# A change to a kernel

A Trainium2 kernel in Tile. Each change is traced through the code before it is run; then its result is given, and at the end why.

## The inputs

From the reference program:

~~~python
kernel_name = 'mk_xattn_ffn_d2_seqx_r8_8b9961'
~~~

The reference program's inputs, by name, type and shape:

~~~text
x: float32 [32, 64, 512]
ctx_4096: float32 [32, 64, 512]
mask_1x1xSxS2_ff0: float32 [1, 1, 64, 64]
L0_xattn_Wq_w: float32 [512, 512]
L0_xattn_Wq_b: float32 [512]
L0_xattn_Wk_w: float32 [512, 512]
L0_xattn_Wk_b: float32 [512]
L0_xattn_fn_w: float32 [512]
L0_xattn_qn_w: float32 [512]
L0_xattn_kn_w: float32 [512]
L0_ffn_c1_w: float32 [16, 512]
L0_ffn_c2_w: float32 [1792, 16]
L0_ffn_w1: float32 [1792, 512]
L0_ffn_w2t: float32 [1792, 512]
L1_xattn_Wq: float32 [4096, 512]
L1_xattn_Wk: float32 [1024, 512]
L1_xattn_Wv: float32 [1024, 512]
L1_xattn_Wo: float32 [512, 4096]
L1_xattn_q_norm_w: float32 [128]
L1_xattn_k_norm_w: float32 [128]
L1_ffn_weight: float32 [512, 512]
L1_ffn_bias: float32 [512]
L1_ffn_centroids: float32 [64, 512]
L1_ffn_assignments: int32 [512]
~~~

## The kernel

This version passes the check below. Parts that the changes do not touch are left out, as marked.

~~~python
from contextlib import ExitStack
import concourse.bass as bass
import concourse.tile as tile
from concourse import mybir
from concourse.masks import make_identity
from concourse._compat import with_exitstack
F32 = mybir.dt.float32
I32 = mybir.dt.int32
AF = mybir.ActivationFunctionType
ALU = mybir.AluOpType
AX = mybir.AxisListType
PSUM = bass.MemoryType.PSUM
P = 128
B = 32
S = 64
D = 512
C = D // P
NT = B * S // P
INTER = 1792
QW = 448
BLK = 32
NBQ = QW // BLK
HC = INTER // 2 // P
RANK = 16
G = 8
J = 4
HD = 128
NCL = 64
# ... lines 29 to 54 left out
):
    nc = tc.nc
    const = ctx.enter_context(tc.tile_pool(name="const", bufs=1))
    small = ctx.enter_context(tc.tile_pool(name="small", bufs=4))
    xpool = ctx.enter_context(tc.tile_pool(name="xpool", bufs=1))
    ident = const.tile([P, P], F32, name="ident")
# ... lines 61 to 63 left out
    eps5 = const.tile([P, 1], F32, name="eps5")
# ... lines 65 to 68 left out
    nc.gpsimd.iota(
        down, pattern=[[-1, BLK]], base=BLK, channel_multiplier=0,
        allow_small_or_imprecise_dtypes=True,
    )
    XG = [xpool.tile([P, 4, D], F32, name=f"x_{i}", tag=f"x_{i}") for i in range(4)]
    X = [XG[t // 4][:, t % 4, :] for t in range(NT)]
    dram = ctx.enter_context(tc.tile_pool(name="dram", bufs=1, space=bass.MemoryType.DRAM))
    def ln_stats(mv, t):
        st = small.tile([P, 6], F32, name="st", tag="st")
# ... lines 78 to 81 left out
    def layernorm(xn, t):
        mv = small.tile([P, 2], F32, name="mv", tag="mv")
        ln_stats(mv, t)
        rs = small.tile([P, 1], F32, name="rs", tag="rs")
        nc.scalar.activation(rs, mv[:, 1:2], AF.Sqrt, bias=eps5)
        nc.vector.reciprocal(rs, rs)
        ln_apply(xn, t, mv[:, 0:1], rs)
    def four_sums(eng, s, w11, w12, w21, w22, right, steps=(0, 1, 2, 3)):
        if right:
            pairs = ((w12, w11), (w22, s[0]), (w22, w12), (w21, s[1]))
        else:
# ... lines 93 to 133 stand in the diff
    with ExitStack() as l0:
        w1pool = l0.enter_context(tc.tile_pool(name="ffnw1", bufs=1, side="right"))
        C1R = w1pool.tile([P, C, 4, 32], F32, name="C1R")
        C2R = w1pool.tile([P, QW], F32, name="C2R")
        nc.vector.memset(C1R, 0.0)
        def place(n):
            return w1pool.tile([P, 2, QW], F32, name=n, tag=n)
        W1 = [[place(f"w1_{u}_{k}") for k in range(4)] for u in range(2)]
        for u in range(2):
            s = [place(f"w1s_{u}_{k}") for k in range(3)]
            W1[u] += [s[0], s[1], W1[u][UNUSED[True]], s[2]]
        with ExitStack() as pa:
            wpool = pa.enter_context(tc.tile_pool(name="l0w", bufs=1))
            wk = pa.enter_context(tc.tile_pool(name="l0work", bufs=2))
            ps_t = pa.enter_context(tc.tile_pool(name="ps_t", bufs=3, space=PSUM))
            ps_m = pa.enter_context(tc.tile_pool(name="ps_m", bufs=3, space=PSUM))
# ... lines 150 to 175 left out
                ss = small.tile([P, 2], F32, name="ss", tag="ss")
# ... lines 177 to 184 left out
                xn = wk.tile([P, 2, D], F32, name="xn", tag="xn")
# ... lines 186 to 190 left out
                qT = wk.tile([P, 2, C, P], F32, name=f"qT_{i}", tag="qT")
                sq = small.tile([P, 4], F32, name="sq4", tag="sq4")
                xT = wk.tile([P, 2, C, P], F32, name="xT", tag="xT")
# ... lines 194 to 206 left out
                    pt = ps_t.tile([P, C, P], F32, name="pt", tag="pt")
# ... lines 208 to 223 left out
            def attend0(i, cn, rs, kb, qT, sq):
# ... lines 225 to 232 left out
                    kT = wk.tile([P, C, P], F32, name="kT", tag="kT")
# ... lines 234 to 244 left out
                nm = small.tile([P, 2], F32, name="nm", tag="nm")
                nc.vector.tensor_reduce(nm, s1, AX.X, ALU.max, negate=True)
                sm = small.tile([P, 2], F32, name="sm", tag="sm")
                for tt in range(2):
                    nc.scalar.activation(
                        s1[:, tt, :], s1[:, tt, :], AF.Exp,
                        bias=nm[:, tt : tt + 1], accum_out=sm[:, tt : tt + 1],
                    )
                nc.vector.reciprocal(sm, sm)
                pa_t = ps_t.tile([P, 2, P], F32, name="pa_t", tag="pt")
                for tt in range(2):
                    nc.tensor.transpose(pa_t[:, tt, :], s1[:, tt, :], ident)
                aT = wk.tile([P, 2, P], F32, name="aT", tag="aT")
                nc.scalar.copy(aT, pa_t)
                return sm, aT
            def add_values(i, cn, sm, aT):
                for tt in range(2):
                    po = ps_m.tile([P, D], F32, name="po", tag="pm")
# ... lines 263 to 268 stand in the diff
                nc.sync.dma_start(WK[:, c, :], wk0[:, c, :])
                if c == 0:
                    nc.sync.dma_start(colt, cols)
            cn = {0: load_context(0)}
            for c in range(C):
                nc.sync.dma_start(WQ[:, c, :], wq0[:, c, :])
            nc.sync.dma_start(bk, bk0.to_broadcast([P, D]))
            nc.sync.dma_start(bq, bq0.to_broadcast([P, D]))
            load_tokens(1)
            ct[1], cn[1] = load_turned(1), load_context(1)
            nc.sync.dma_start(fnb, fnw.to_broadcast([P, D]))
# ... lines 280 to 286 left out
            for i in range(NP + 2):
# ... lines 288 to 290 left out
                if i == 1:
                    for q in range(4):
                        nc.sync.dma_start(C1R[:, :, q, 0:RANK], c1)
                        nc.sync.dma_start(C2R[32 * q : 32 * q + RANK, :], c2[:, q * QW : (q + 1) * QW])
                if 1 <= i < 5:
                    u, kk = (i - 1) // 2, (i - 1) % 2
                    for n in range(2):
                        nc.sync.dma_start(
                            W1[u][2 * kk + n],
                            w1[:, 2 * kk : 2 * kk + 2, (2 * u + n) * QW : (2 * u + n + 1) * QW],
                        )
# ... lines 302 to 307 stand in the diff
                    held[i] = (rs, *done)
                if i + 1 < NP:
                    ready = norm(i + 1, cn[i + 1])
                if 2 <= i:
# ... lines 312 to 314 left out
        with ExitStack() as pb:
            wk = pb.enter_context(tc.tile_pool(name="ffnwork", bufs=2, reuse_waits="tile"))
            gpool = pb.enter_context(tc.tile_pool(name="ffng", bufs=1, reuse_waits="tile"))
            w2pool = pb.enter_context(
                tc.tile_pool(name="ffnw2", bufs=1, side="right", reuse_waits="tile")
            )
            ps_p = pb.enter_context(tc.tile_pool(name="ps_p", bufs=4, space=PSUM, reuse_waits="tile"))
            ps_t = pb.enter_context(tc.tile_pool(name="ps_t1", bufs=2, space=PSUM, reuse_waits="tile"))
            ps_i = pb.enter_context(tc.tile_pool(name="ps_i", bufs=1, space=PSUM, reuse_waits="tile"))
# ... lines 324 to 331 left out
            def prep(p):
                xT = wk.tile([P, C, 2 * P], F32, name=f"xT2_{p}", tag="xT2")
# ... lines 334 to 354 left out
            def chosen(z, u):
                es = []
                for m in range(2):
# ... lines 358 to 377 left out
                    turned = nc.gpsimd.tensor_tensor(e, e, down_b, ALU.mult)
# ... lines 379 to 384 left out
            def front(xq, e, u):
                g = [gpool.tile([P, 2, QW], F32, name="g", tag="g", bufs=3) for m in range(2)]
                def mm(i, ps, first):
                    for c in range(2):
                        nc.tensor.matmul(
                            ps, xq[LEFT[i]][:, c, :], W1[u][RIGHT[i]][:, c, :],
                            start=first and c == 0, stop=c == 1, skip_group_check=True,
                        )
                def keep(n, ps):
                    h = wk.tile([P, QW], F32, name=f"hk{n}", tag="hk", bufs=3)
                    nc.scalar.copy(h, ps)
                    return h
                def put(m, n, ps, kept):
                    if (m, n) == (1, 1):
                        ps = keep(3, ps)
                    if kept is not None:
# ... lines 401 to 407 stand in the diff
                    gT = gpool.tile([P, HC, P], F32, name="gT", tag=f"gT{m}{u}")
                    for a, n in ((0, 4), (4, HC - 4)):
                        pt = ps_t.tile([P, n, P], F32, name="ptg", tag="pt")
                        for k in range(n):
                            nc.tensor.transpose(pt[:, k, :], g[m][:, (a + k) * P : (a + k + 1) * P], ident)
                        nc.scalar.copy(gT[:, a : a + n, :], pt)
                    gq[2 * m + u] = gT
            def back(p, gq):
                s = [gpool.tile([P, HC, P], F32, name=f"gs{k}", tag=f"gs{k}") for k in range(3)]
                q = gq + [s[0], s[1], gq[UNUSED[False]], s[2]]
                four_sums(nc.gpsimd, q[4:], *gq, False)
                def mm(i, ps, first):
                    for c in range(HC):
                        nc.tensor.matmul(
                            ps, q[LEFT[i]][:, c, :], W2[RIGHT[i]][:, c, :],
                            start=first and c == 0, stop=c == HC - 1, skip_group_check=True,
                        )
                def add(m, n, ps):
                    xq = X[2 * p + m][:, 256 * n : 256 * n + 256]
# ... lines 427 to 435 stand in the diff
            e, first = chosen(z, 0)
            xq = sums(xT)
            last = None
            for p in range(NP):
                if last is not None:
                    turn(last[1], last[0], 1)
                g = front(xq, e, 0)
                e, after = chosen(z, 1)
                if p == 0:
                    for steps, ins in (((0, 1), first), ((2, 3), after)):
                        with tc.issue_after(ins.ins):
                            four_sums(nc.gpsimd, W2[4:], *W2[:4], True, steps)
                if p + 1 < NP:
                    xT, z = prep(p + 1)
                if last is not None:
                    back(p - 1, last[0])
# ... lines 452 to 454 left out
                if p + 1 < NP:
                    e, _ = chosen(z, 0)
                g = front(xq, e_now, 1)
                if p + 1 < NP:
                    xq = sums(xT)
                last = (gq, g)
# ... lines 461 to 539 stand in the diff
            v = ct.rearrange("p (h c) (t a k) -> p a h c t k", h=2, a=2, k=P)
            q = [v[:, a, h].rearrange("p c t k -> p t c k") for a in range(2) for h in range(2)]
            s = [cpool.tile([P, 2, 2, P], F32, name=f"sc_{T}_{k}", tag=f"sc_{k}") for k in range(4)]
# ... lines 543 to 631 stand in the diff
            mx = small.tile([P, 2, 8], F32, name="mx", tag="mx")
            nc.vector.tensor_reduce(mx[:, 0, :], pr, AX.X, ALU.max)
            nc.gpsimd.tensor_tensor(
                pr, pr, mx[:, 0, :, None].to_broadcast([P, 8, S]), ALU.subtract
            )
            nc.scalar.activation(pr, pr, AF.Exp)
            nc.vector.tensor_reduce(mx[:, 1, :], pr, AX.X, ALU.add)
            nc.vector.reciprocal(mx[:, 1, :], mx[:, 1, :])
            nc.gpsimd.tensor_tensor(
# ... lines 641 to 693 stand in the diff
            nc.scalar.activation(e, pl, AF.Exp, bias=nm[:, 0:1], scale=10.0, accum_out=nm[:, 1:2])
# ... lines 695 to 772 stand in the diff
    import concourse.bacc as bacc
    from concourse.bass_utils import run_bass_kernel_spmd
    a = {k: np.asarray(v) for k, v in inputs.items()}
    def rows(w):
        return w.T.reshape(-1, P, w.shape[0]).transpose(1, 0, 2)
    def by_chunk(v):
        return v.reshape(-1, P).T
    xf = a["x"].reshape(B * S, D)
    ctx = a["ctx_4096"].reshape(B * S, D)
    kv = np.concatenate(
# ... lines 783 to 814 left out
    arrays, args = {}, []
    for name, v in laid.items():
        v = np.ascontiguousarray(v)
        arrays[f"in_{name}"] = v
        args.append(
            nc.dram_tensor(f"in_{name}", v.shape, mybir.dt.from_np(v.dtype), kind="ExternalInput").ap()
# ... lines 821 to 826 left out
~~~

## The check

Each version is built for the chip and then run in the instruction-level simulator with its race detector on. The run must end, and the outputs must be finite and agree with the reference within bounds. A version can fail by a data race, a semaphore race, a deadlock, NaN or inf, wrong values, a read of memory that it has not written, or a refusal by the build. The simulator fills memory that was never written with NaN and refuses most reads of bytes that still belong to an earlier tile. Tile gives a tile its slot at its first write; tiles of one tag take their slots in the order in which the code first writes them, while other ready work may be reordered; a deadlock over slots is found when the kernel is built.

## Change 1, to the kernel above

~~~diff
--- before.py
+++ after.py
@@ -93,41 +93,61 @@
             pairs = ((w21, w22), (s[0], w11), (w11, w21), (w12, s[1]))
         for k in steps:
             op = ALU.add if k == 0 and not right else ALU.subtract
-            eng.tensor_tensor(s[k], *pairs[k], op)
+            ins = eng.tensor_tensor(s[k], *pairs[k], op)
+        return ins.ins
     ORDER = (1, 5, 6, 2, 7, 3, 4)
     UNUSED = {False: 2, True: 1}
     LEFT = {1: 0, 2: 1, 3: 7, 4: 3, 5: 4, 6: 5, 7: 6}
     RIGHT = {1: 0, 2: 2, 3: 3, 4: 7, 5: 4, 6: 5, 7: 6}
     def winograd(bank, mm, keep, put):
-        b1 = bank()
+        b1 = bank(0)
         mm(1, b1, True)
         e1 = keep(0, b1)
-        b2 = bank()
+        yield
+        b2 = bank(1)
         mm(5, b2, True)
         e5 = keep(1, b2)
+        yield
         mm(6, b1, False)
         u2 = keep(2, b1)
-        b3 = bank()
+        yield
+        b3 = bank(2)
         mm(2, b3, True)
         put(0, 0, b3, e1)
+        yield
         mm(7, b1, False)
         put(1, 1, b1, e5)
+        yield
         mm(3, b2, False)
         put(0, 1, b2, u2)
+        yield
         mm(4, b1, False)
         put(1, 0, b1, None)
-    def q_quarter(g, k):
-        return wq1[g][:, 2 * (k % 2) : 2 * (k % 2) + 2, 256 * (k // 2) : 256 * (k // 2) + 256]
+        yield
+    def together(*parts):
+        for _ in zip(*parts):
+            pass
+    Q_AT = {o: i for i, o in enumerate((1, 6, 7, 4, 5, 2, 3))}
+    O_AT = {o: i for i, o in enumerate((1, 2, 7, 4, 5, 6, 3))}
+    PARTS = (slice(0, 4), slice(4, 7))
+    Q_FINE = {n: i for i, n in enumerate((1, 7, 2, 4, 5, 6, 3))}
+    Q_HALVES = [dram.tile([P, 7, 7, P], F32, name=f"wqs_{g}", tag=f"wqs_{g}") for g in range(G)]
+    O_HALVES = [
+        [
+            [
+                dram.tile([P, p.stop - p.start, P], F32, name=f"wos_{g}_{n}_{k}", tag=f"wos_{g}_{n}_{k}")
+                for k, p in enumerate(PARTS)
+            ]
+            for n in range(8)
+        ]
+        for g in range(G)
+    ]
     def kv_quarter(p, k):
         return wkv1[2 * p + k % 2][:, 2 * (k // 2) : 2 * (k // 2) + 2, :]
-    def o_quarter(g, k):
-        return wo1[g][:, 2 * (k // 2) : 2 * (k // 2) + 2, 256 * (k % 2) : 256 * (k % 2) + 256]
-    def kept(name, n):
-        return [
-            [dram.tile([P, 2, 256], F32, name=f"{name}_{g}_{k}", tag=f"{name}_{g}_{k}") for k in range(4)]
-            for g in range(n)
-        ]
-    WQS, WKS, WOS = kept("wqs", G), kept("wks", G // 2), kept("wos", G)
+    WKS = [
+        [dram.tile([P, 2, 256], F32, name=f"wks_{g}_{k}", tag=f"wks_{g}_{k}") for k in range(4)]
+        for g in range(G // 2)
+    ]
     def transposed(ps, src):
         for c in range(C):
             nc.tensor.transpose(ps[:, c, :], src[:, c * P : (c + 1) * P], ident)
@@ -263,6 +283,24 @@
                     nc.tensor.matmul(po, aT[:, tt, :], cn[:, tt, :], start=True, stop=True)
                     xt = X[2 * i + tt]
                     nc.vector.scalar_tensor_tensor(xt, po, sm[:, tt : tt + 1], xt, ALU.mult, ALU.add)
+            def query_weights(g):
+                w = wpool.tile([P, 7, 7, P], F32, name=f"wprep_{g}", tag="wprep")
+                for o, r, c in ((1, 0, 0), (2, 0, 1), (7, 1, 0), (4, 1, 1)):
+                    for k in range(2):
+                        nc.sync.dma_start(
+                            w[:, 2 * k : 2 * k + 2, Q_AT[o], :],
+                            wq1[g][:, 2 * c + k, 256 * (1 - r) : 256 * (1 - r) + 256].rearrange(
+                                "p (r x) -> p r x", x=P
+                            ),
+                        )
+                four_sums(
+                    nc.gpsimd, [w[:, 0:4, Q_AT[o], :] for o in (5, 6, 7, 3)],
+                    *(w[:, 0:4, Q_AT[o], :] for o in (1, 2, 7, 4)), False,
+                )
+                n = [w[:, Q_FINE[i]] for i in range(1, 8)]
+                four_sums(nc.gpsimd, [n[4], n[5], n[6], n[2]], n[0], n[1], n[6], n[3], False)
+                for i in ORDER:
+                    nc.sync.dma_start(Q_HALVES[g][:, Q_FINE[i]], n[i - 1])
             load_tokens(0)
             ct = {0: load_turned(0)}
             for c in range(C):
@@ -302,6 +340,8 @@
                 if i in (4, 6):
                     w = W1[(i - 4) // 2]
                     four_sums(nc.gpsimd, w[4:], *w[:4], True)
+                if 1 <= i <= G:
+                    query_weights(i - 1)
                 if i < NP:
                     xn, rs = ready
                     done = project(i, ct.pop(i), xn, rs)
@@ -401,7 +441,7 @@
                         nc.vector.tensor_add(kept, ps, kept)
                         ps = kept
                     nc.vector.scalar_tensor_tensor(g[m][:, n, :], ps, 0.0, e[m][:, n], ALU.max, ALU.mult)
-                winograd(lambda: ps_p.tile([P, QW], F32, name="ph", tag="pp"), mm, keep, put)
+                together(winograd(lambda k: ps_p.tile([P, QW], F32, name="ph", tag="pp"), mm, keep, put))
                 return [t.rearrange("p n c -> p (n c)") for t in g]
             def turn(g, gq, u):
                 for m in range(2):
@@ -427,9 +467,11 @@
                     nc.vector.tensor_add(xq, xq, ps)
                 def keep(n, ps):
                     add(*((0, 0), (1, 1), (0, 1))[n], ps)
-                winograd(
-                    lambda: ps_p.tile([P, 256], F32, name="po", tag="pp"), mm, keep,
-                    lambda m, n, ps, kept: add(m, n, ps),
+                together(
+                    winograd(
+                        lambda k: ps_p.tile([P, 256], F32, name="po", tag="pp"), mm, keep,
+                        lambda m, n, ps, kept: add(m, n, ps),
+                    )
                 )
             NP = NT // 2
             xT, z = prep(0)
@@ -461,79 +503,119 @@
             turn(last[1], last[0], 1)
             back(NP - 1, last[0])
     with ExitStack() as pc:
-        weights = ExitStack()
+        weights = pc.enter_context(ExitStack())
         wst = weights.enter_context(tc.tile_pool(name="l1w", bufs=1, side="right", reuse_waits="tile"))
-        cpool = pc.enter_context(tc.tile_pool(name="l1ctx", bufs=1, reuse_waits="tile"))
-        lpool = pc.enter_context(tc.tile_pool(name="l1ffn", bufs=1, reuse_waits="tile"))
-        wk = pc.enter_context(tc.tile_pool(name="l1work", bufs=2, reuse_waits="tile"))
-        ps_j = pc.enter_context(tc.tile_pool(name="ps_j", bufs=3, space=PSUM, reuse_waits="tile"))
-        ps_c = pc.enter_context(tc.tile_pool(name="ps_c", bufs=1, space=PSUM, reuse_waits="tile"))
-        ps_v = pc.enter_context(tc.tile_pool(name="ps_v", bufs=1, space=PSUM, reuse_waits="tile"))
-        ps_1 = pc.enter_context(tc.tile_pool(name="ps_1", bufs=2, space=PSUM, reuse_waits="tile"))
-        msk = wk.tile([P, S], F32, name="msk", bufs=1)
+        tokens_pool = pc.enter_context(ExitStack())
+        cpool = tokens_pool.enter_context(
+            tc.tile_pool(name="l1ctx", bufs=1, side="right", reuse_waits="tile")
+        )
+        wk = pc.enter_context(tc.tile_pool(name="l1work", bufs=1, reuse_waits="tile"))
+        ps = pc.enter_context(tc.tile_pool(name="ps_l1", bufs=1, space=PSUM, reuse_waits="tile"))
+        msk = wk.tile([P, S], F32, name="msk")
         nc.sync.dma_start(msk[0:S, :], mask)
         nc.sync.dma_start(msk[S:P, :], mask)
         msk_b = msk[:, None, :].to_broadcast([P, 8, S])
-        wkc = wk.tile([P, 1], F32, name="wkc", bufs=1)
+        wkc = wk.tile([P, 1], F32, name="wkc")
         nc.vector.tensor_mul(wkc, colt[:, 12:13], colt[:, 13:14])
         nc.vector.tensor_scalar(wkc, wkc, float(HD) ** -0.5, None, ALU.mult)
-        ones32 = wk.tile([P, 32], F32, name="ones32", bufs=1)
+        ones32 = wk.tile([P, 32], F32, name="ones32")
         nc.vector.memset(ones32, 1.0)
-        WD = lpool.tile([P, C, D], F32, name="WD")
-        CE = lpool.tile([P, C, NCL], F32, name="CE")
-        bdb = lpool.tile([P, D], F32, name="bdb")
-        hits = lpool.tile([P, NCL], F32, name="hits")
-        nc.vector.memset(hits, 0.0)
-        asg = lpool.tile([NCL, D], F32, name="asg")
-        asg_i = lpool.tile([NCL, D], I32, name="asg_i")
-        row = lpool.tile([NCL, 1], F32, name="row")
-        nc.gpsimd.iota(
-            row, pattern=[[0, 1]], base=0, channel_multiplier=1, allow_small_or_imprecise_dtypes=True
-        )
-        YD = [dram.tile([P, D], F32, name=f"yd_{t}", tag=f"yd_{t}") for t in range(12)]
-        def load_weights(w_in, sums, n, T, right, tag, bufs):
-            use = RIGHT if right else LEFT
+        Z = wk.tile([P, 7, 2, 2, P], F32, name="Z")
+        ZO = wk.tile([P, 7, 2, 2, P], F32, name="ZO")
+        def one_bank(shape, name):
+            return ps.tile(shape, F32, name=name, tag="p1", bufs=3)
+        turn_no = [0]
+        def banks(shape, part, both):
+            odd = turn_no[0] % 2
+            def bank(k):
+                if k == 2 and part == 1:
+                    return one_bank(shape, "b")
+                tag = "c2" if k == 2 else f"c{(k + odd) % 2}"
+                return ps.tile(shape, F32, name="b", tag=tag, bufs=1 if k == 2 else 2)
+            return bank
+        def stored(ins, last):
+            tc.add_manual_dep(
+                ins.ins, last.ins.name,
+                mybir.DependencyInfo(mybir.DependencyClass.Sync, mybir.DependencyReason.DATA),
+                reason="stored after its use",
+            )
+        def kv_weights(p, T):
             out = {
-                i: wst.tile([P, 2, 256], F32, name=f"{tag}_{n}_{i}", tag=tag, bufs=bufs) for i in ORDER
+                i: wst.tile([P, 2, 256], F32, name=f"wkv_{p}_{i}", tag="wA", bufs=12) for i in ORDER
             }
-            by = {use[i]: w for i, w in out.items()}
-            by[UNUSED[right]] = by[6]
+            by = {RIGHT[i]: w for i, w in out.items()}
+            by[UNUSED[True]] = by[6]
             if T == 0:
-                for k in (1, 0, 3, 2) if right else (2, 3, 0, 1):
-                    nc.sync.dma_start(by[k], w_in(n, k))
-                four_sums(nc.gpsimd, [by[k] for k in range(4, 8)], *(by[k] for k in range(4)), right)
-                for k in range(4):
-                    nc.sync.dma_start(sums[n][k], by[4 + k])
+                for k in (1, 0, 3, 2):
+                    nc.sync.dma_start(by[k], kv_quarter(p, k))
+                four_sums(nc.gpsimd, [by[k] for k in range(4, 8)], *(by[k] for k in range(4)), True)
             else:
                 for i in ORDER:
-                    k = use[i]
-                    nc.sync.dma_start(out[i], w_in(n, k) if k < 4 else sums[n][k - 4])
+                    k = RIGHT[i]
+                    nc.sync.dma_start(out[i], kv_quarter(p, k) if k < 4 else WKS[p][k - 4])
             return out
-        def bank():
-            return ps_j.tile([P, 2, 256], F32, name="b", tag="pj")
-        def products(out, lhs, rhs, first):
-            for h in range(2):
-                for c in range(2):
-                    nc.tensor.matmul(
-                        out[:, h, :], lhs(h, c), rhs(h, c),
-                        start=first and h == 0 and c == 0, stop=c == 1, skip_group_check=True,
-                    )
-        def sbuf_keep(n, ps):
-            e = wk.tile([P, 2, 256], F32, name=f"keep{n}", tag="keep", bufs=4)
-            nc.scalar.copy(e, ps)
-            return e
+        def two_parts(name):
+            return [
+                wst.tile([P, 4, P], F32, name=f"{name}A", tag="wA", bufs=12),
+                wst.tile([P, 3, P], F32, name=f"{name}B", tag="wB", bufs=9),
+            ]
+        def query_weights(g):
+            out = {}
+            for n in ORDER:
+                out[n] = two_parts(f"wq_{g}_{n}")
+                for w, p in zip(out[n], PARTS):
+                    nc.sync.dma_start(w, Q_HALVES[g][:, Q_FINE[n], p, :])
+            return out
+        def output_weights(g, T):
+            out = {n: two_parts(f"wo_{g}_{n}") for n in ORDER}
+            if T > 0:
+                for n in ORDER:
+                    for w, d in zip(out[n], O_HALVES[g][n]):
+                        nc.sync.dma_start(w, d)
+                return out
+            fine = {1: (0, 0), 7: (0, 1), 3: (1, 1), 2: (1, 0)}
+            for n, (r, c) in fine.items():
+                nc.sync.dma_start(
+                    out[n][0][:, 0:3:2, :],
+                    wo1[g][:, r, :].rearrange("p (k c x) -> p c k x", k=2, c=2)[:, c],
+                )
+                for w, k in ((out[n][0][:, 1, :], 0), (out[n][1][:, 2, :], 1)):
+                    nc.sync.dma_start(w, wo1[g][:, 2 + r, 256 * k + 128 * c : 256 * k + 128 * c + 128])
+            for n in fine:
+                at = {o: out[n][i // 4][:, i % 4, :] for o, i in O_AT.items()}
+                four_sums(
+                    nc.gpsimd, [at[o] for o in (5, 6, 7, 4)], *(at[o] for o in (1, 7, 2, 3)), True
+                )
+            for k, eng in enumerate((nc.vector, nc.gpsimd)):
+                four_sums(
+                    eng, [out[n][k] for n in (5, 6, 7, 4)], *(out[n][k] for n in (1, 7, 2, 3)), True
+                )
+            return out
         def tokens(T):
-            xt = cpool.tile([P, C, 512], F32, name=f"xt_{T}", tag="xt")
+            xc = cpool.tile([P, 7, 2, 2, P], F32, name=f"xc_{T}", tag="xc")
+            xs = cpool.tile([P, 3, 7, P], F32, name=f"xs_{T}", tag="xs")
+            at = Q_AT
             for a in range(4):
-                xn = cpool.tile([P, D], F32, name="xn1", tag="xn1", bufs=2)
+                xn = wk.tile([P, D], F32, name="xn1", tag="xn1", bufs=2)
                 layernorm(xn, 4 * T + a)
-                pt = ps_1.tile([P, C, P], F32, name="ptx", tag="p1")
+                pt = one_bank([P, C, P], "ptx")
                 transposed(pt, xn)
-                nc.scalar.copy(xt[:, :, a * P : (a + 1) * P], pt)
-            q = [xt[:, 2 * i : 2 * i + 2, 256 * j : 256 * j + 256] for i in range(2) for j in range(2)]
-            s = [cpool.tile([P, 2, 256], F32, name=f"tx_{T}_{k}", tag=f"tx_{k}") for k in range(4)]
-            four_sums(nc.gpsimd, s, *q, True)
-            return q + s
+                lo, hi = (at[1], at[2]) if a < 2 else (at[7], at[3])
+                nc.scalar.copy(
+                    xc[:, lo : hi + 1 : hi - lo, :, a % 2, :], pt.rearrange("p (a b) t -> p a b t", b=2)
+                )
+            four_sums(
+                nc.vector, [xc[:, at[o]] for o in (5, 6, 7, 4)], *(xc[:, at[o]] for o in (1, 7, 2, 3)), True
+            )
+            n = {
+                1: xc[:, :, 0, 0, :], 7: xc[:, :, 0, 1, :], 2: xc[:, :, 1, 0, :], 3: xc[:, :, 1, 1, :],
+                5: xs[:, 0], 6: xs[:, 1], 4: xs[:, 2],
+            }
+            for p, eng in zip(PARTS, (nc.gpsimd, nc.vector)):
+                four_sums(
+                    eng, [n[i][:, p] for i in (5, 6, 7, 4)], *(n[i][:, p] for i in (1, 7, 2, 3)), True
+                )
+            return n
         def context(T):
             ct = cpool.tile([P, C, 512], F32, name=f"ct_{T}", tag="ct")
             nc.sync.dma_start(ct, cT[T])
@@ -543,89 +625,127 @@
             four_sums(nc.gpsimd, s, *q, False)
             return q + s
         def project_kv(cts, gp, T):
-            w = load_weights(kv_quarter, WKS, gp, T, True, "wkv", 6)
+            w = kv_weights(gp, T)
             kv = [wk.tile([P, 4, 2 * HD], F32, name=f"kv{k}", tag="kv", bufs=3) for k in range(2)]
             def mm(i, ps, first):
-                products(ps, lambda h, c: cts[LEFT[i]][:, h, c, :], lambda h, c: w[i][:, c, :], first)
+                for h in range(2):
+                    for c in range(2):
+                        last = nc.tensor.matmul(
+                            ps[:, h, :], cts[LEFT[i]][:, h, c, :], w[i][:, c, :],
+                            start=first and h == 0 and c == 0, stop=c == 1, skip_group_check=True,
+                        )
+                if T == 0 and RIGHT[i] >= 4:
+                    stored(nc.sync.dma_start(WKS[gp][RIGHT[i] - 4], w[i]), last)
+            def quarter(a, k):
+                return kv[k].rearrange("p (t a) c -> p a t c", a=2)[:, a]
+            def keep(n, ps):
+                o = quarter(*((0, 0), (1, 1), (0, 1))[n])
+                nc.scalar.copy(o, ps)
+                return o
             def put(a, k, ps, kept):
-                o = kv[k].rearrange("p (t a) c -> p a t c", a=2)[:, a]
                 if kept is None:
+                    nc.scalar.copy(quarter(a, k), ps)
+                else:
+                    nc.vector.tensor_add(kept, ps, kept)
+            together(winograd(banks([P, 2, 256], 0, False), mm, keep, put))
+            turn_no[0] += 1
+            return kv
+        def fine_product(ps, w, left, right, part, first):
+            for k, o in enumerate(range(part.start, part.stop)):
+                last = nc.tensor.matmul(
+                    ps[:, k, :], left(k, o), right(k, o),
+                    start=first and k == 0, stop=True, skip_group_check=True,
+                )
+            return last
+        def project_q(xts, g, T):
+            w = query_weights(g)
+            def chain(k, part):
+                def mm(n, ps, first):
+                    fine_product(
+                        ps, w, lambda i, o: w[n][k][:, i, :], lambda i, o: xts[n][:, o, :], part, first
+                    )
+                def keep(n, ps):
+                    o = Z[(slice(None), part) + ((0, 0), (1, 1), (0, 1))[n]]
                     nc.scalar.copy(o, ps)
-                else:
-                    nc.vector.tensor_add(o, ps, kept)
-            winograd(bank, mm, sbuf_keep, put)
-            return kv
-        def project_q(xts, g, T):
-            w = load_weights(q_quarter, WQS, g, T, False, "wq", 7)
-            qT = wk.tile([P, 8, J, S], F32, name="qT1", tag="qT1", bufs=1)
-            qsq = wk.tile([P, 8, J, S], F32, name="qsq", tag="qsq", bufs=1)
-            def mm(i, ps, first):
-                products(
-                    ps, lambda h, c: w[i][:, c, h * HD : (h + 1) * HD],
-                    lambda h, c: xts[RIGHT[i]][:, c, :], first,
-                )
-            def quarter(t, hh, th):
-                return t[:, 4 * th : 4 * th + 4, 2 * hh : 2 * hh + 2, :].rearrange("p b j t -> p j b t")
-            def put(hh, th, ps, kept):
-                o = quarter(qT, hh, th)
-                ps = ps.rearrange("p j (b t) -> p j b t", t=S)
-                if kept is None:
-                    nc.scalar.copy(o, ps)
-                else:
-                    nc.vector.tensor_add(o, ps, kept.rearrange("p j (b t) -> p j b t", t=S))
-                o = qT[:, 4 * th : 4 * th + 4, 2 * hh : 2 * hh + 2, :]
-                nc.scalar.activation(
-                    qsq[:, 4 * th : 4 * th + 4, 2 * hh : 2 * hh + 2, :], o, AF.Square
-                )
-            winograd(bank, mm, sbuf_keep, put)
-            return qT, qsq
-        def norms(kv, qsq):
-            ksq = wk.tile([P, 4, HD], F32, name="ksq", tag="ksq", bufs=1)
+                    return o
+                def put(i, j, ps, kept):
+                    if kept is None:
+                        nc.scalar.copy(Z[:, part, i, j, :], ps)
+                    else:
+                        nc.vector.tensor_add(kept, ps, kept)
+                return winograd(banks([P, part.stop - part.start, P], k, True), mm, keep, put)
+            together(*(chain(k, p) for k, p in enumerate(PARTS)))
+            turn_no[0] += 1
+            z = [Z[:, i] for i in range(7)]
+            V, G_ = nc.vector, nc.gpsimd
+            for eng, o, a, b in (
+                (V, 1, 0, 1), (G_, 2, 1, 2), (V, 1, 1, 4), (G_, 3, 2, 3), (V, 6, 1, 6), (G_, 4, 2, 4),
+                (V, 5, 0, 5),
+            ):
+                eng.tensor_tensor(z[o], z[a], z[b], ALU.add)
+        def of_tile(t):
+            return Z[:, 3 + t // 2 : 6 + t // 2 : 2, :, t % 2, :]
+        def norms(kv):
+            ksq = wk.tile([P, 4, HD], F32, name="ksq", tag="ksq")
             nc.scalar.activation(ksq, kv[:, :, 0:HD], AF.Square)
             ss = small.tile([P, 20], F32, name="ss20", tag="ss20")
             nc.vector.tensor_reduce(ss[:, 0:4], ksq, AX.X, ALU.add)
-            pr = ps_1.tile([P, 512], F32, name="pr", tag="p1")
+            pr = one_bank([P, 512], "pr")
             for r in range(4):
+                qsq = wk.tile([P, J, P], F32, name="qsq", tag="qsq", bufs=2)
+                nc.scalar.activation(qsq.rearrange("p (a b) t -> p a b t", b=2), of_tile(r), AF.Square)
                 nc.tensor.matmul(
-                    pr[32 * r : 32 * r + 32, :], ones32,
-                    qsq[:, 2 * r : 2 * r + 2].rearrange("p b j t -> p (b j t)"),
+                    pr[32 * r : 32 * r + 32, :], ones32, qsq.rearrange("p j t -> p (j t)"),
                     start=True, stop=True,
                 )
-            rt = wk.tile([P, 512], F32, name="rt", tag="rt", bufs=1)
+            rt = wk.tile([P, 2, J, S], F32, name="rt", tag="rt")
             nc.scalar.activation(ss[:, 0:4], ss[:, 0:4], AF.Sqrt, bias=eps5, scale=1.0 / HD)
-            nc.scalar.activation(rt, pr, AF.Sqrt, bias=eps5, scale=1.0 / HD)
-            pt = ps_1.tile([P, 4, P], F32, name="prt", tag="p1")
-            for k in range(4):
-                nc.tensor.transpose(pt[:, k, :], rt[:, k * P : (k + 1) * P], ident)
+            nc.scalar.activation(
+                rt.rearrange("p b j t -> p j b t"), pr.rearrange("p (j b t) -> p j b t", b=2, t=S),
+                AF.Sqrt, bias=eps5, scale=1.0 / HD,
+            )
+            pt = one_bank([P, 4, P], "prt")
+            for b in range(2):
+                for pp in range(2):
+                    nc.tensor.transpose(
+                        pt[:, 2 * b + pp, :],
+                        rt[:, b, 2 * pp : 2 * pp + 2, :].rearrange("p j t -> p (j t)"), ident,
+                    )
             nc.vector.reciprocal(ss[:, 0:4], ss[:, 0:4])
             nc.vector.reciprocal(
                 ss[:, 4:20].rearrange("p (r k b) -> p b k r", k=2, b=2),
                 pt.rearrange("p (b k) (r x) -> p b k r x", k=2, x=32)[:, :, :, :, 0],
             )
             return ss
-        def keys(kv, ss):
-            kn = wk.tile([P, 4, HD], F32, name="kn", tag="ksq", bufs=1)
-            nc.vector.tensor_mul(
-                kn, kv[:, :, 0:HD], ss[:, 0:4, None].to_broadcast([P, 4, HD])
-            )
-            pt = ps_1.tile([P, 4, P], F32, name="ptk1", tag="p1")
+        def keys(kv):
+            pt = one_bank([P, 4, P], "ptk1")
             for a in range(4):
-                nc.tensor.transpose(pt[:, a, :], kn[:, a, :], ident)
-            kT = wk.tile([P, 512], F32, name="kT1", tag="kT1")
+                nc.tensor.transpose(pt[:, a, :], kv[:, a, 0:HD], ident)
+            kT = wk.tile([P, 512], F32, name="kT1", tag="kT1", bufs=2)
             nc.vector.tensor_scalar(kT, pt.rearrange("p a t -> p (a t)"), wkc, None, ALU.mult)
             return kT
-        def softmax(h, qT, kT, ss):
-            sc = ps_c.tile([P, 8, S], F32, name="sc", tag="sc")
+        def softmax(h, kT, ss):
+            st = one_bank([P, 2, J * S], "st")
+            for a in range(2):
+                for b in range(2):
+                    bb = 2 * (2 * h + a) + b
+                    nc.tensor.matmul(
+                        st[b * S : (b + 1) * S, a, :], kT[:, bb * S : (bb + 1) * S],
+                        of_tile(2 * h + a)[:, :, :, b * S : (b + 1) * S], start=True, stop=True,
+                    )
+            turned = wk.tile([P, 2, J * S], F32, name="turned", tag="prob", bufs=4)
+            for a in range(2):
+                nc.scalar.activation(
+                    turned[:, a, :], st[:, a, :], AF.Copy, scale=ss[:, 2 * h + a : 2 * h + a + 1]
+                )
+            sc = one_bank([P, 8, S], "sc")
             for a in range(2):
                 for pp in range(2):
-                    for b in range(2):
-                        bb = 2 * (2 * h + a) + b
-                        nc.tensor.matmul(
-                            sc[:, 4 * a + 2 * pp + b, :],
-                            qT[:, bb, 2 * pp : 2 * pp + 2, :].rearrange("p h t -> p (h t)"),
-                            kT[:, bb * S : (bb + 1) * S], start=True, stop=True,
-                        )
-            pr = wk.tile([P, 8, S], F32, name="prob", tag="prob", bufs=3)
+                    nc.tensor.transpose(
+                        sc[:, 4 * a + 2 * pp : 4 * a + 2 * pp + 2, :].rearrange("p b s -> p (b s)"),
+                        turned[:, a, pp * P : (pp + 1) * P], ident,
+                    )
+            pr = wk.tile([P, 8, S], F32, name="prob", tag="prob", bufs=4)
             r = ss[:, 4 + 8 * h : 12 + 8 * h, None].to_broadcast([P, 8, S])
             nc.vector.tensor_mul(pr, sc, r)
             nc.gpsimd.tensor_tensor(pr, pr, msk_b, ALU.add)
@@ -641,53 +761,145 @@
                 pr, pr, mx[:, 1, :, None].to_broadcast([P, 8, S]), ALU.mult
             )
             return pr
-        def attend(oT, h, kv, pr):
-            pt = ps_1.tile([P, 2, 2, P], F32, name="pta", tag="p1")
+        def attend(oc, h, kv, pr):
+            pt = one_bank([P, 2, 2, P], "pta")
             for a in range(2):
                 for pp in range(2):
                     k = 4 * a + 2 * pp
                     nc.tensor.transpose(
                         pt[:, a, pp, :], pr[:, k : k + 2, :].rearrange("p b s -> p (b s)"), ident
                     )
-            aT = wk.tile([P, 2, 2 * P], F32, name="aT1", tag="aT1", bufs=1)
+            aT = wk.tile([P, 2, 2 * P], F32, name="aT1", tag="aT1")
             nc.scalar.copy(aT, pt.rearrange("p a b t -> p a (b t)"))
-            pv = ps_v.tile([P, 2, 2, 2 * P], F32, name="pv", tag="pv")
+            pv = [one_bank([P, 2, 2 * P], f"pv{b}") for b in range(2)]
             for a in range(2):
                 for b in range(2):
                     rows = slice(b * S, (b + 1) * S)
                     nc.tensor.matmul(
-                        pv[:, b, a, :], kv[rows, 2 * h + a, HD : 2 * HD], aT[rows, a, :],
+                        pv[b][:, a, :], kv[rows, 2 * h + a, HD : 2 * HD], aT[rows, a, :],
                         start=True, stop=True,
                     )
+            o = oc[:, 2 * h : 2 * h + 2].rearrange("p c i a t -> p a (c i) t")
             for b, eng in ((0, nc.vector.tensor_copy), (1, nc.scalar.copy)):
-                o = oT[:, 2 * h : 2 * h + 2, :, b * S : (b + 1) * S]
-                eng(o, pv[:, b].rearrange("p a (j t) -> p a j t", t=S))
-        def out_sums(oT):
-            v = oT.rearrange("p (t a) (h c) k -> p a h t c k", a=2, h=2)
-            q = [v[:, a, h] for a in range(2) for h in range(2)]
-            s = [wk.tile([P, 2, 2, P], F32, name=f"so{k}", tag=f"so{k}", bufs=1) for k in range(4)]
-            four_sums(nc.gpsimd, s, *q, False)
-            return q + s
+                eng(o[:, :, :, b * S : (b + 1) * S], pv[b].rearrange("p a (j t) -> p a j t", t=S))
+        def attended(kv, probs):
+            oc = wk.tile([P, 7, 2, 2, P], F32, name="oc", tag="oc")
+            os = wk.tile([P, 3, 7, P], F32, name="os", tag="os")
+            for h in range(2):
+                attend(oc, h, kv, probs[h])
+            at = O_AT
+            four_sums(
+                nc.gpsimd, [oc[:, at[o]] for o in (5, 6, 7, 3)], *(oc[:, at[o]] for o in (1, 2, 7, 4)), False
+            )
+            n = {
+                1: oc[:, :, 0, 0, :], 2: oc[:, :, 1, 0, :], 7: oc[:, :, 0, 1, :], 4: oc[:, :, 1, 1, :],
+                5: os[:, 0], 6: os[:, 1], 3: os[:, 2],
+            }
+            for p, eng in zip(PARTS, (nc.vector, nc.gpsimd)):
+                four_sums(
+                    eng, [n[i][:, p] for i in (5, 6, 7, 3)], *(n[i][:, p] for i in (1, 2, 7, 4)), False
+                )
+            return n
         def project_out(ots, g, T):
-            w = load_weights(o_quarter, WOS, g, T, True, "wo", 7)
-            xq = XG[T].rearrange("p (t a) (h c) -> p a h t c", a=2, h=2)
-            def mm(i, ps, first):
-                products(ps, lambda h, c: ots[LEFT[i]][:, h, c, :], lambda h, c: w[i][:, c, :], first)
-            def add(i, j, ps):
-                nc.vector.tensor_add(xq[:, i, j], xq[:, i, j], ps)
-            def keep(n, ps):
-                add(*((0, 0), (1, 1), (0, 1))[n], ps)
-            winograd(bank, mm, keep, lambda i, j, ps, kept: add(i, j, ps))
-        def clusters(t, xT):
-            xn = cpool.tile([P, D], F32, name="xn1", tag="xn1", bufs=2)
+            w = output_weights(g, T)
+            def chain(k, part):
+                fresh = set()
+                def mm(n, ps, first):
+                    last = fine_product(
+                        ps, w, lambda i, o: ots[n][:, o, :], lambda i, o: w[n][k][:, i, :], part, first
+                    )
+                    if T == 0:
+                        stored(nc.sync.dma_start(O_HALVES[g][n][k], w[n][k]), last)
+                def add(i, j, ps):
+                    o = ZO[:, part, i, j, :]
+                    if g == 0 and (i, j) not in fresh:
+                        fresh.add((i, j))
+                        nc.scalar.copy(o, ps)
+                    else:
+                        nc.vector.tensor_add(o, ps, o)
+                def keep(n, ps):
+                    add(*((0, 0), (1, 1), (0, 1))[n], ps)
+                return winograd(
+                    banks([P, part.stop - part.start, P], k, True), mm, keep,
+                    lambda i, j, ps, kept: add(i, j, ps),
+                )
+            together(*(chain(k, p) for k, p in enumerate(PARTS)))
+            turn_no[0] += 1
+            if g == G - 1:
+                z = {o: ZO[:, i] for o, i in O_AT.items()}
+                def x(i, j):
+                    return XG[T][:, 2 * i : 2 * i + 2, 256 * j : 256 * j + 256].rearrange(
+                        "p t (c k) -> p t c k", k=P
+                    )
+                def add(o, a):
+                    nc.vector.tensor_add(o, o, a)
+                add(x(0, 0), z[1])
+                add(z[6], z[1])
+                add(z[7], z[6])
+                add(x(1, 0), z[7])
+                add(x(1, 0), z[4])
+                add(x(1, 1), z[7])
+                add(x(1, 1), z[5])
+                add(x(0, 0), z[2])
+                add(z[6], z[5])
+                add(x(0, 1), z[6])
+                add(x(0, 1), z[3])
+        units = [(T, g) for T in range(4) for g in range(G)]
+        with tc.high_priority(offset=300):
+            cts = context(0)
+        kvs = project_kv(cts, 0, 0)
+        xts = tokens(0)
+        last = None
+        project_q(xts, 0, 0)
+        ss = norms(kvs[0])
+        kT = keys(kvs[0])
+        for n, (T, g) in enumerate(units):
+            kv = kvs[g % 2]
+            probs = [softmax(h, kT, ss) for h in range(2)]
+            if n + 1 < len(units):
+                T2, g2 = units[n + 1]
+                if g2 == 0:
+                    xts, cts = tokens(T2), context(T2)
+                if g2 % 2 == 0:
+                    kvs = project_kv(cts, g2 // 2, T2)
+                project_q(xts, g2, T2)
+            if last is not None:
+                project_out(*last)
+            last = (attended(kv, probs), g, T)
+            if n + 1 < len(units):
+                ss = norms(kvs[g2 % 2])
+                kT = keys(kvs[g2 % 2])
+        tokens_pool.close()
+        fpool = pc.enter_context(tc.tile_pool(name="l1ffn", bufs=1, side="right", reuse_waits="tile"))
+        WD = fpool.tile([P, C, D], F32, name="WD")
+        nc.sync.dma_start(WD, wd)
+        CE = wk.tile([P, C, NCL], F32, name="CE")
+        nc.sync.dma_start(CE, cent)
+        bdb = wk.tile([P, D], F32, name="bdb", tag="rt")
+        nc.sync.dma_start(bdb, bd.to_broadcast([P, D]))
+        hits = wk.tile([P, NCL], F32, name="hits")
+        nc.vector.memset(hits, 0.0)
+        hit = wk.tile([P, NT], F32, name="hit")
+        row = wk.tile([NCL, 1], F32, name="row")
+        nc.gpsimd.iota(
+            row, pattern=[[0, 1]], base=0, channel_multiplier=1, allow_small_or_imprecise_dtypes=True
+        )
+        asg_i = wk.tile([NCL, D], I32, name="asg_i", tag="qsq", bufs=2)
+        nc.sync.dma_start(asg_i, assign.to_broadcast([NCL, D]))
+        asg = wk.tile([NCL, D], F32, name="asg", tag="qsq", bufs=2)
+        nc.vector.tensor_copy(asg, asg_i)
+        nc.vector.tensor_scalar(asg, asg, row, None, ALU.is_equal)
+        xT = [fpool.tile([P, C, P], F32, name=f"xT4_{t}", tag=f"xT4_{t}") for t in range(NT)]
+        def clusters(t):
+            xn = wk.tile([P, D], F32, name="xn1", tag="xn1", bufs=2)
             layernorm(xn, t)
-            pt = ps_1.tile([P, C, P], F32, name="pt4", tag="p1")
+            pt = one_bank([P, C, P], "pt4")
             transposed(pt, xn)
-            nc.scalar.copy(xT, pt)
-            pl = ps_1.tile([P, NCL], F32, name="pl", tag="p1")
+            nc.scalar.copy(xT[t], pt)
+            pl = one_bank([P, NCL], "pl")
             for c in range(C):
-                nc.tensor.matmul(pl, xT[:, c, :], CE[:, c, :], start=c == 0, stop=c == C - 1)
-            nm = small.tile([P, 3], F32, name="nm4", tag="nm4")
+                nc.tensor.matmul(pl, xT[t][:, c, :], CE[:, c, :], start=c == 0, stop=c == C - 1)
+            nm = small.tile([P, 2], F32, name="nm4", tag="nm4")
             nc.vector.tensor_reduce(nm[:, 0:1], pl, AX.X, ALU.max)
             nc.vector.tensor_scalar(nm[:, 0:1], nm[:, 0:1], -10.0, None, ALU.mult)
             e = small.tile([P, NCL], F32, name="e4", tag="e4", bufs=2)
@@ -695,78 +907,31 @@
             nc.vector.reciprocal(nm[:, 1:2], nm[:, 1:2])
             nc.vector.tensor_scalar(e, e, nm[:, 1:2], 0.01, ALU.mult, ALU.is_gt)
             nc.vector.tensor_max(hits, hits, e)
-            nc.vector.tensor_reduce(nm[:, 2:3], e, AX.X, ALU.max)
-            return nm[:, 2:3]
-        def dense(t, xT, hit, y):
-            pd = ps_j.tile([P, D], F32, name="pd", tag="pj")
-            for c in range(C):
-                nc.tensor.matmul(pd, xT[:, c, :], WD[:, c, :], start=c == 0, stop=c == C - 1)
-            nc.vector.tensor_add(y, pd, bdb)
-            nc.vector.scalar_tensor_tensor(y, y, hit, X[t], ALU.mult, ALU.add)
-        units = [(T, g) for T in range(4) for g in range(G)]
-        with tc.high_priority(offset=400):
-            cts = context(0)
-        xts = tokens(0)
-        nc.sync.dma_start(WD, wd)
-        nc.sync.dma_start(CE, cent)
-        nc.sync.dma_start(bdb, bd.to_broadcast([P, D]))
-        nc.sync.dma_start(asg_i, assign.to_broadcast([NCL, D]))
-        nc.vector.tensor_copy(asg, asg_i)
-        nc.vector.tensor_scalar(asg, asg, row, None, ALU.is_equal)
-        kvs = project_kv(cts, 0, 0)
-        qT, qsq = project_q(xts, 0, 0)
-        ss = norms(kvs[0], qsq)
-        kT = keys(kvs[0], ss)
-        last = None
-        for n, (T, g) in enumerate(units):
-            kv = kvs[g % 2]
-            probs = [softmax(h, qT, kT, ss) for h in range(2)]
-            if last is not None:
-                project_out(*last)
-            oT = wk.tile([P, 4, J, P], F32, name="oT", tag="oT")
-            for h in range(2):
-                attend(oT, h, kv, probs[h])
-            last = (out_sums(oT), g, T)
-            if T > 0 and 1 <= g <= 4:
-                t = 4 * (T - 1) + g - 1
-                xT = wk.tile([P, C, P], F32, name="xT4", tag="xT4", bufs=1)
-                hit = clusters(t, xT)
-                y = cpool.tile([P, D], F32, name="y", tag="xn1", bufs=2)
-                dense(t, xT, hit, y)
-                nc.sync.dma_start(YD[t], y)
-            if n + 1 < len(units):
-                T2, g2 = units[n + 1]
-                if g2 == 0:
-                    xts, cts = tokens(T2), context(T2)
-                if g2 % 2 == 0:
-                    kvs = project_kv(cts, g2 // 2, T2)
-                qT, qsq = project_q(xts, g2, T2)
-                ss = norms(kvs[g2 % 2], qsq)
-                kT = keys(kvs[g2 % 2], ss)
+            nc.vector.tensor_reduce(hit[:, t : t + 1], e, AX.X, ALU.max)
+        for t in range(8):
+            clusters(t)
         project_out(*last)
-        weights.close()
-        ypool = pc.enter_context(tc.tile_pool(name="ypool", bufs=1, side="right", reuse_waits="tile"))
-        Y = [ypool.tile([P, D], F32, name=f"y_{t}", tag=f"y_{t}") for t in range(NT)]
-        for t in range(12):
-            nc.sync.dma_start(Y[t], YD[t])
-        last = []
-        for t in range(12, NT):
-            xT = ypool.tile([P, C, P], F32, name=f"xT4_{t}", tag=f"xT4_{t}")
-            last.append((t, xT, clusters(t, xT), Y[t]))
-        pn = ps_1.tile([NCL, 1], F32, name="pn", tag="p1")
+        for t in (8, 9, 12, 10, 13, 11, 14, 15):
+            clusters(t)
+        pn = one_bank([NCL, 1], "pn")
         nc.tensor.matmul(pn, hits, ones, start=True, stop=True)
         csel = small.tile([NCL, 1], F32, name="csel", tag="csel")
         nc.vector.tensor_scalar(csel, pn, 0.5, None, ALU.is_gt)
         cselb = small.tile([NCL, P], F32, name="cselb", tag="cselb", bufs=1)
         nc.vector.tensor_copy(cselb, csel.to_broadcast([NCL, P]))
-        prs = ps_1.tile([P, D], F32, name="prs", tag="p1")
+        prs = one_bank([P, D], "prs")
         nc.tensor.matmul(prs, cselb, asg, start=True, stop=True)
-        rsel = wk.tile([P, D], F32, name="rsel", tag="xT4", bufs=1)
+        rsel = wk.tile([P, D], F32, name="rsel", tag="ksq")
         nc.scalar.copy(rsel, prs)
-        for args in last:
-            dense(*args)
         for t in range(NT):
-            nc.vector.copy_predicated(X[t], rsel.bitcast(I32), Y[t])
+            pd = ps.tile([P, D], F32, name="pd", tag=f"c{t % 2}", bufs=2)
+            for c in range(C):
+                nc.tensor.matmul(pd, xT[t][:, c, :], WD[:, c, :], start=c == 0, stop=c == C - 1)
+            y = wk.tile([P, D], F32, name="y", tag="prob", bufs=4)
+            nc.vector.tensor_add(y, pd, bdb)
+            nc.vector.scalar_tensor_tensor(y, y, hit[:, t : t + 1], rsel, ALU.mult, ALU.mult)
+            eng = nc.gpsimd if t < 12 else nc.vector
+            eng.tensor_tensor(X[t], X[t], y, ALU.add)
             nc.sync.dma_start(out[t * P : (t + 1) * P, :], X[t])
 def kernel(**inputs):
     import numpy as np
~~~

### Trace

1. The diff, hunk by hunk.
- Helpers: `four_sums` returns `ins.ins`. `winograd` becomes a generator with `bank(k)` and seven yields. New names are `together`, `Q_AT`, `O_AT`, `PARTS`, `Q_FINE`, and DRAM tiles `Q_HALVES`, `O_HALVES`.
- Phase A: `query_weights` uses tile `wprep` [P,7,7,P] and is called for i = 1..8.
- FFN: both `winograd` calls are wrapped in `together`.
- Layer 1 setup: pools `l1w` and `l1ctx` on the right, `l1work` at bufs=1, and one PSUM pool with tags p1, c0, c1, c2. `Z` and `ZO` are added. Weight loads and `tokens` are rewritten.
- `project_kv`, `project_q`, `norms`, `keys`, `softmax`, `attend`, `attended`, `project_out` and the unit loop are rewritten.
- Tail: `fpool`, clusters, then a dense loop that ends in an add instead of `copy_predicated`.

2. Does `together` lose work? With two generators, `zip` advances part 0 and then part 1. There are seven yields, and the last follows `put(1, 0, ...)`. The eighth `next` stops part 0 while part 1 has already run everything. The single-part FFN calls run fully too, in the old order.

3. Products: b1 holds P1, then P1+P6, +P7, +P4. b2 holds P5, then +P3. b3 holds P2. In the new `keep`, e1 lands in (0,0), e5 in (1,1) and P1+P6 in (0,1), and `put` adds to those same places. (1,0) comes last. These are the four correct quarters.

4. Phase A weights: `w[:, 2*k:2*k+2, Q_AT[o], :]` fills fine slots 0..3. `Q_FINE` names them 1, 7, 2, 4, i.e. a11, a21, a12, a22, which agrees with k as column and the x block as row. Coarse sums go to 5, 6, 7, 3 from (1, 2, 7, 4) in left form, and product 7 overwrites a21 after its last other use. The fine sums repeat this over all seven coarse slots, so all 49 blocks are written before the stores. `256 * (1 - r)` looks reversed; it is taken up in step 6.

5. `tokens`: for a < 2 the slice is 0:6:5, slots 0 and 5 (products 1, 2). For a ≥ 2 it is 2:7:4, slots 2 and 6 (products 7, 3). These are b11, b21 and b12, b22. The sums to 5, 6, 7, 4 are in right form. `xs` rows serve fine 5, 6, 4, each written for slots 0:4 and 4:7 before `project_q` reads them.

6. `project_q` combination: z1=P1+P6, z2=+P7, z1+=P5, z3=z2+P4 (C21), z6=z1+P3 (C12), z4=z2+P5 (C22), z5=P1+P2 (C11). `of_tile(0)` takes slots 3 and 5, C21 then C11. `of_tile(2)` takes 4 and 6, C22 then C12. Row 1 comes first, and row 1 was loaded from columns 0..255, so heads are in order. The reversal closes.

7. PSUM: p1 has 3 banks, c0 and c1 two each, c2 one, total 8. Every tile is at most [P,4,P] = 2048 bytes. Two chains take both c0 and both c1 slots, plus c2 and one p1. `odd` is read when `banks` is called, before `turn_no` grows. `attend` holds pta, pv0 and pv1, three p1 slots, and none waits on a fourth. The row tiles at partitions 0 and 64 write separate banks; the Trainium skill's PSUM page forbids different row tiles to access the same bank at the same time.

8. Accumulation bits: `start=first and k == 0` clears the whole bank, the other blocks of the first product overwrite, and later products add. Each chain's b1, b2 and b3 own their banks, so no start clears another group.

9. `softmax`: st rows are (b, key) and columns (head, t). The Copy scale `ss[:, 2h+a]` is the key norm of tile 2h+a on the same partitions. The transpose puts (head, t) on partitions at index 4a+2pp+b, as `r` and the mask expect. `keys` no longer normalises, so the norm is applied once. The matmul's rhs has free shape [2,2,64] against an output of 256. The counts agree; whether the builder demands equal rank is not shown. `turned` and `prob` take 4 slots per unit, and both `pr` tiles are released by `attended` before the next unit.

10. `norms`: pr columns are (j, b, t) and the copy writes them as (b, j, t). Each transpose takes block 2b+pp, matching the reciprocal's (b k).

11. Output side: `oc` slots 2h, 2h+1 are products 1, 2 then 7, 4. The inner dims are contraction, then token. `n[2]` uses [1,0] and `n[7]` uses [0,1], correct for a12 and a21. `output_weights` at T = 0 fills slots 0 and 2 from row r, slot 1 from row 2+r, and slot 6 as part B index 2. The sums fill 4, 5 and 3. `ZO` at g = 0 copies each quarter on its first touch, including (1,0) in the last `put`, so no NaN is added. At g = 7 the eleven adds give the four quarters of X.

12. Slots: wA has 12 and wB 9, while the largest simultaneous need is seven of each. kv has 3, namely the old odd tile plus two new ones at each even g2. `Z` is overwritten only after this unit's softmax, and `oc`/`os` only after `project_out(*last)`. Each store follows its matmul by `stored`, and the T = 1 loads read written tiles. The index 0 tiles of `O_HALVES` are never read.

13. Space in layer 1: xpool 32768. wst 24576+13824 = 38400. cpool 14336+10752+8192+8192 = 41472. wk: Z and ZO 28672, kv 12288, ksq 2048, qsq 4096, rt 2048, kT1 4096, prob 8192, aT1 2048, oc 14336, os 10752, xn1 4096, small named tiles about 1792; sum 94464. Total 207104 against about 208 KiB, leaving about 5,700 for const and small. The printed ones are ident 512, cselb 512, e4 512, and the rest about 1 to 2 KiB. It fits on the printed lines; the omitted const tiles are unseen. `fpool` is 8192+32768 = 40960, under the freed 41472. Phase A gains 25088 bytes, and its total cannot be formed.

14. Tail: `bdb`, `asg_i`, `asg`, `rsel` and `y` reuse finished tags of equal size. Clusters 0..11 read X already final; 12..15 come after or wait on the last `project_out`. X + y·hit·rsel equals the old predicated copy, since rsel is 0 or 1. GpSimd touches only SBUF. Right-side pools close in stack order.

15. Weighing: no fault was found. The riskiest new accesses are the strided rhs in `softmax`, where sizes agree, and the reads of `Z` slots 3..6, closed by the seven adds of `project_q`. The residual risks are the thin SBUF margin and operand checks in the build. The forecast is a pass.

Verdict before the run: it passes the check (chance of passing: 77 in 100).

### Result

The version passed the check.

## Why change 1 passed

A near version was refused by the build:

~~~text
AssertionError: matmul: the stationary operand (lhsT) lowers to [[512, 128], [128, 2], [1, 64]], which must be a [K, M] pattern with exactly one free dimension (got 3 dims including the partition dim); slice or rearrange lhsT so its free dims merge (the compiler back end: "RHS AP can only have one free dimension")
  line 976, in kernel: tile_kernel(tc, *args)
  line 841, in tile_kernel: ss = norms(kvs[0])
  line 706, in norms: nc.tensor.transpose(pt[:, 2 * b + pp, :], rt[:, 2 * pp : 2 * pp + 2, b, :], ident)
~~~

From that version to this one (the hunks that bear on the fault; 3 others are left out):

~~~diff
--- before.py
+++ after.py
@@ -698,11 +699,17 @@
                     start=True, stop=True,
                 )
-            rt = wk.tile([P, J, 2, S], F32, name="rt", tag="rt")
+            rt = wk.tile([P, 2, J, S], F32, name="rt", tag="rt")
             nc.scalar.activation(ss[:, 0:4], ss[:, 0:4], AF.Sqrt, bias=eps5, scale=1.0 / HD)
-            nc.scalar.activation(rt.rearrange("p j b t -> p (j b t)"), pr, AF.Sqrt, bias=eps5, scale=1.0 / HD)
+            nc.scalar.activation(
+                rt.rearrange("p b j t -> p j b t"), pr.rearrange("p (j b t) -> p j b t", b=2, t=S),
+                AF.Sqrt, bias=eps5, scale=1.0 / HD,
+            )
             pt = one_bank([P, 4, P], "prt")
             for b in range(2):
                 for pp in range(2):
-                    nc.tensor.transpose(pt[:, 2 * b + pp, :], rt[:, 2 * pp : 2 * pp + 2, b, :], ident)
+                    nc.tensor.transpose(
+                        pt[:, 2 * b + pp, :],
+                        rt[:, b, 2 * pp : 2 * pp + 2, :].rearrange("p j t -> p (j t)"), ident,
+                    )
             nc.vector.reciprocal(ss[:, 0:4], ss[:, 0:4])
             nc.vector.reciprocal(
@@ -711,26 +718,32 @@
             )
             return ss
-        def keys(kv, ss):
-            kn = wk.tile([P, 4, HD], F32, name="kn", tag="ksq")
-            nc.vector.tensor_mul(
-                kn, kv[:, :, 0:HD], ss[:, 0:4, None].to_broadcast([P, 4, HD])
-            )
+        def keys(kv):
             pt = one_bank([P, 4, P], "ptk1")
             for a in range(4):
-                nc.tensor.transpose(pt[:, a, :], kn[:, a, :], ident)
+                nc.tensor.transpose(pt[:, a, :], kv[:, a, 0:HD], ident)
             kT = wk.tile([P, 512], F32, name="kT1", tag="kT1", bufs=2)
             nc.vector.tensor_scalar(kT, pt.rearrange("p a t -> p (a t)"), wkc, None, ALU.mult)
             return kT
         def softmax(h, kT, ss):
+            st = one_bank([P, 2, J * S], "st")
+            for a in range(2):
+                for b in range(2):
+                    bb = 2 * (2 * h + a) + b
+                    nc.tensor.matmul(
+                        st[b * S : (b + 1) * S, a, :], kT[:, bb * S : (bb + 1) * S],
+                        of_tile(2 * h + a)[:, :, :, b * S : (b + 1) * S], start=True, stop=True,
+                    )
+            turned = wk.tile([P, 2, J * S], F32, name="turned", tag="prob", bufs=4)
+            for a in range(2):
+                nc.scalar.activation(
+                    turned[:, a, :], st[:, a, :], AF.Copy, scale=ss[:, 2 * h + a : 2 * h + a + 1]
+                )
             sc = one_bank([P, 8, S], "sc")
             for a in range(2):
                 for pp in range(2):
-                    for b in range(2):
-                        bb = 2 * (2 * h + a) + b
-                        nc.tensor.matmul(
-                            sc[:, 4 * a + 2 * pp + b, :],
-                            Z[:, 3 + 2 * pp + h, :, a, b * S : (b + 1) * S],
-                            kT[:, bb * S : (bb + 1) * S], start=True, stop=True,
-                        )
+                    nc.tensor.transpose(
+                        sc[:, 4 * a + 2 * pp : 4 * a + 2 * pp + 2, :].rearrange("p b s -> p (b s)"),
+                        turned[:, a, pp * P : (pp + 1) * P], ident,
+                    )
             pr = wk.tile([P, 8, S], F32, name="prob", tag="prob", bufs=4)
             r = ss[:, 4 + 8 * h : 12 + 8 * h, None].to_broadcast([P, 8, S])
~~~

The easiest place to break is the shape of the stationary operand. The transpose makes its data operand lhsT, and the message states the rule: lhsT needs "exactly one free dimension".

The near version kept `rt` as `[P, J, 2, S]` and sliced `rt[:, 2 * pp : 2 * pp + 2, b, :]`. That lowers to the printed `[[512, 128], [128, 2], [1, 64]]`: two runs of 64 that lie 128 apart and cannot merge.

The passing version allocates `rt` as `[P, 2, J, S]`, so `rt[:, b, 2 * pp : 2 * pp + 2, :]` is 128 adjacent elements. The reordering moves into the ScalarE write `rt.rearrange("p b j t -> p j b t")`.

The near `softmax` had a second such operand, `Z[:, 3 + 2 * pp + h, :, a, b * S : (b + 1) * S]`, with two runs of 64 at step 256. The build stopped earlier, so its refusal is not run. Now contiguous `kT[:, bb * S : (bb + 1) * S]` is stationary and strided `of_tile(2 * h + a)` is moving. The scores come out with keys on partitions, and contiguous slices of `turned` restore the layout. The key norm, dropped from `keys`, returns once as the Copy's `scale`.

On a chip. No chip run of this version is shown, and a pass in the simulator leaves that open.

The trace in hindsight. The forecast was right. Steps 6, 9 and 10 carry the changed score path, and their index maps recount correctly. Step 10 checks only the column order of `rt`; no step tests whether a stationary operand has one free dimension, the rule that separates the two versions.

Step 11 is incomplete in "The sums fill 4, 5 and 3": those are the slots that the loads left empty. The destinations `at[5]`, `at[6]`, `at[7]`, `at[4]` are slots 4, 5, 2 and 3, so slot 2 is overwritten too, by the third sum, after the first sum has read it; the third sum is also its last reader.

The pass settles step 9's doubt about the three-free-dimension rhs against a flat output, and step 13's doubt about space, which rested on left-out const tiles. The 207104 bytes recount exactly.

To carry over. When a change feeds a strided or permuted view to a matmul or transpose, check that the stationary operand's free dimensions merge into one. If they do not, reorder at the write that produces the tile, or make the strided view the moving operand and recheck the output's layout.
